# A change to a kernel

A Trainium2 kernel in raw Bass. Each change is traced through the code before it is run; then its result is given, and at the end why.

## The inputs

The reference program's inputs, by name, type and shape:

~~~text
L0_attn_X: float32 [4, 1024, 256]
L0_attn_Wq: float32 [256, 256]
L0_attn_Wk: float32 [256, 256]
L0_attn_Wv: float32 [256, 256]
L0_attn_Wo: float32 [256, 256]
L0_ffn_SU_ug: float32 [256]
L0_ffn_SU_dp: float32 [1024]
L0_ffn_Wscale_ug: float32 [2048]
L0_ffn_Wscale_dp: float32 [256]
L0_ffn_W_up: float32 [1024, 256]
L0_ffn_W_gate: float32 [1024, 256]
L0_ffn_W_down: float32 [256, 1024]
~~~

## The kernel

This version passes the check below. Parts that the changes do not touch are left out, as marked.

~~~python
import concourse.bass as bass
from concourse import mybir
from contextlib import ExitStack
F32 = mybir.dt.float32
F32R = mybir.dt.float32r
BF16 = mybir.dt.bfloat16
ALU = mybir.AluOpType
ACT = mybir.ActivationFunctionType
AX = mybir.AxisListType
P = 128
B, T, D, H, DH = (4, 1024, 256, 16, 16)
INTER = 1024
SCALE = DH ** (-0.5)
EPS = 1e-05
CH = 512
NTOK = B * T
NCHUNK = NTOK // CH
QC = T // CH
TPC = CH // P
DC = D // P
# ... lines 21 to 23 left out
NG = H // HG
NU = B * NG
# ... lines 26 to 34 left out
LAST = NCHUNK - 1
# ... lines 36 to 42 left out
STEPS = [(0, (0,)), (0, (1,)), (0, (2, 3))] + [(1, (j,)) for j in range(6)] + [(1, (6, 7))]
NS = len(STEPS)
C0_STEPS = sum(c == 0 for c, _ in STEPS)
first = lambda c, j: max(0, P * j - CH * c)
diagonal = lambda s: P * STEPS[s][1][0] >= CH * STEPS[s][0]
NDIAG = sum(diagonal(s) for s in range(NS))
DIAG_TO = [sum(diagonal(x) for x in range(s + 1)) for s in range(NS)]
def key_blocks(s):
    c, js = STEPS[s]
    at = 0
    for j in js:
        yield j, at, first(c, j), CH - first(c, j)
        at += CH - first(c, j)
WIDTH = [sum(b[3] for b in key_blocks(s)) for s in range(NS)]
nth_step = lambda u, s: NS * u + s
# ... lines 58 to 108 left out
NR = NS // 2
NROUND = NR * (NU + 1)
ROUND_TILES = 4
steps_at = lambda z: (z // NR - 1, 2 * (z % NR)) if z >= NR else None
tiles_at = lambda z: [(z // NR, ROUND_TILES * (z % NR) + k) for k in range(ROUND_TILES)] if z < NR * NU else []
round_of = lambda u, s: NR * (u + 1) + s // 2
PV_BANK = 7
LATE_HALVES = ((PV_BANK, slice(0, CH // 2)), (5, slice(CH // 2, CH)))
END = round_of(NU - 1, 0)
FIN = ((LAST - 1, slice(0, CH)), (LAST, slice(0, CH // 2)), (LAST, slice(CH // 2, CH)))
CHAIN = [{'load': -3, 'recip': -2, 'keep': -1, 'spread': 0, 'scale': 1, 'high': 2, 'low': 2, 'more': 3, 'piece': 5,
          'sum': 5, 'out': 6},
         {'load': 5, 'recip': 6, 'keep': 7, 'spread': 8, 'scale': 9, 'high': 10, 'low': 10, 'more': 11, 'piece': 12,
# ... lines 122 to 127 left out
for what, later in (('load', -2), ('recip', -1), ('keep', -1), ('spread', 0), ('scale', 1), ('high', 2), ('low', 2)):
    chain_at[END + later, what] = LAST - 1
for what, later in (('load', 1), ('recip', 1), ('keep', 2), ('spread', 2), ('scale', 2), ('high', 3), ('low', 3)):
# ... lines 131 to 133 left out
at = lambda z, what: chain_at.get((z, what))
# ... lines 135 to 141 left out
jobs_at = [[] for _ in range(NROUND)]
for v in range(NU):
    jobs_at[NR * v + 2].append(('rows', v, 0))
    jobs_at[NR * v + NR].append(('rows', v, 1))
for (z, what), ch in chain_at.items():
    if what == 'piece':
        jobs_at[z] += [('piece', ch, o) for o in range(DC)]
jobs_at[END + 2].append(('divide', LAST - 1, 0))
for o in range(DC):
    jobs_at[END + 3 + o].append(('piece', LAST - 1, o))
for z in range(NROUND):
    left = slots_at(z) - sum(j[0] == 'piece' for j in jobs_at[z])
# ... lines 154 to 160 left out
for z in range(NROUND - 1):
# ... lines 162 to 166 left out
job_round = {j: z for z in range(NROUND) for j in jobs_at[z]}
# ... lines 168 to 174 left out
    for bank in banks:
        holder[bank] = what
kept_open = False
for z in range(NROUND):
    if z == END + 2:
        give(('late heads', NU - 1, QC - 1), (LATE_HALVES[1][0],))
# ... lines 181 to 191 left out
    spare = [0, 1] if tiles else [4, KEPT] if z < NROUND - 1 else [KEPT, 4]
    ends_kept = kept_open or any(j[0] == 'down' for j in jobs)
    for m, j in enumerate(jobs):
# ... lines 195 to 197 left out
        if turn_of(j) not in bank_of:
            if j[0] == 'down' or (j[:2] != ('piece', LAST - 1) and (m == 0 or (not now and m == 3)) and not ends_kept):
# ... lines 200 to 217 left out
for o in range(DC):
    bank_of['piece', LAST, o, 1] = PAIR_A[o]
    give(('piece', LAST, o, 1), (PAIR_A[o],))
    bank_of['piece', LAST, o, 2] = LATE_HALVES[o][0]
# ... lines 222 to 228 left out
        sem = lambda name: ctx.enter_context(nc.semaphore(name))
# ... lines 230 to 263 left out
    for which, dst, lead, tail in ((0, q, DH, 0), (1, k, 0, IMAGES)):
# ... lines 265 to 320 left out
def hidden_low(pool, sh, n, ib):
    m = nth_hid(n, ib)
    pool.wait_ge(sh.hh_ok, m + 1)
    pool.tensor_tensor(sh.hid_lo[:, ib, :], sh.a_sb[:, m % NA, :], sh.hid_hi[:, ib, :].bitcast(F32),
                       op=ALU.subtract).then_inc(sh.hl_ok, 1)
# ... lines 326 to 328 left out
def first_block(nc, ps, io, scr, sh):
# ... lines 330 to 332 left out
    with ctx:
        sb = lambda name, shape, dt=F32: ctx.enter_context(nc.sbuf_tensor(name, shape, dt))
        sem = lambda name: ctx.enter_context(nc.semaphore(name))
# ... lines 336 to 436 left out
        def _(pool):
# ... lines 438 to 443 left out
            def rotate(c, which):
                pool.wait_ge(turned, 2 * c + which + 1)
                r = rot[which]
                pool.tensor_tensor(r[:, 0, 0, :], r[:, 0, 0, :], r[:, 0, 1, :], op=ALU.subtract)
                pool.tensor_tensor(r[:, 1, 0, :], r[:, 1, 0, :], r[:, 1, 1, :], op=ALU.add).then_inc(rot_ok[which], 1)
            def queries_low(c):
                pool.wait_ge(kind_hi_ok[0], c + 1)
                pool.wait_ge(rot_ok[0], c + 1)
                pool.tensor_tensor(kinds[0][:, 2:4, :], rot[0][:, :, 0, :], kinds[0][:, 0:2, :].bitcast(F32),
                                   op=ALU.subtract).then_inc(kind_lo_ok[0], 1)
            def fold_down(stage):
# ... lines 455 to 460 left out
                for o, op in ((0, ALU.add), (1, ALU.subtract)):
# ... lines 462 to 612 left out
        def _(act):
# ... lines 614 to 621 left out
            def take_xh(c):
# ... lines 623 to 629 left out
                act.copy(xh[c % 2][:, :, :], ps[:, bank:bank + 2, :]).then_inc(xh_ok, 1)
            def kinds_high(c, which):
# ... lines 632 to 634 left out
                act.copy(kinds[which][:, 0:2, :], rot[which][:, :, 0, :]).then_inc(kind_hi_ok[which], 1)
            def take_v(c, n):
# ... lines 637 to 639 left out
                act.copy(v_st[:, n], ps[:, pair_at['V', c] + n, :].rearrange(
# ... lines 641 to 660 left out
            act.copy(wqkv_hi[:, :, 0:2 * D], wqkv[:, :, 0:2 * D]).then_inc(wq_hi, 1)
# ... lines 662 to 666 left out
            act.copy(wqkv_hi[:, :, 2 * D:], wqkv[:, :, 2 * D:]).then_inc(wq_hi, 1)
            ups = lambda k, place: [j for j in jobs_in(k, place) if j[0] == 'up']
            def hidden_high(n, ib):
# ... lines 670 to 672 left out
                act.copy(sh.hid_hi[:, ib, :], sh.a_sb[:, nth_hid(n, ib) % NA, :]).then_inc(sh.hh_ok, 1)
# ... lines 674 to 705 left out
        def _(dve):
# ... lines 707 to 722 left out
            def take_xl(c):
                bank = pair_at['X', c]
                dve.wait_ge(xh_ok, c + 1)
                dve.tensor_tensor(xl[c % 2][:, :, :], ps[:, bank:bank + 2, :], xh[c % 2][:, :, :].bitcast(F32),
                                  op=ALU.subtract).then_inc(xl_ok, 1)
# ... lines 728 to 738 left out
            def kinds_low(c, which):
                dve.wait_ge(kind_hi_ok[which], c + 1)
                dve.tensor_tensor(kinds[which][:, 2:4, :], rot[which][:, :, 0, :], kinds[which][:, 0:2, :].bitcast(F32),
                                  op=ALU.subtract).then_inc(kind_lo_ok[which], 1)
            def fold_down_last():
                dve.wait_ge(d_fold, 2)
                src, dst = (wd[:, i].rearrange('p (a two b) n -> p a two b n', two=2, b=4) for i in range(2))
                for o, op in ((0, ALU.add), (1, ALU.subtract)):
                    last = dve.tensor_tensor(dst[:, :, o], src[:, :, 0], src[:, :, 1], op=op)
                last.then_inc(d_fold, 1)
            def weights_low(i):
                bank = pair_at['W', i]
                dve.wait_ge(w_hi, i + 1)
                if i < NUG:
                    for o in range(DC):
                        cols = slice(UG_PARTS[i] * PART, (UG_PARTS[i] + 1) * PART)
                        last = dve.scalar_tensor_tensor(sh.wug_lo[:, o, cols], ps[:, bank + o, :], su_ug_s[:, o:o + 1],
                                                        sh.wug_hi[:, o, cols].bitcast(F32), ALU.mult, ALU.subtract)
                else:
                    for k in range(4):
                        ib = 4 * (i - NUG) + k
                        last = dve.scalar_tensor_tensor(sh.wd_lo[:, ib, :], ps[:, bank + k // 2, k % 2 * D:(k % 2 + 1) * D],
                                                        su_dp_s[:, ib:ib + 1], sh.wd_hi[:, ib, :].bitcast(F32),
                                                        ALU.mult, ALU.subtract)
                last.then_inc(w_lo, 1)
            def weights_rest(part):
                cols = slice(0, 2 * D) if part == 0 else slice(2 * D, 3 * D)
                dve.wait_ge(wq_hi, part + 1)
                dve.tensor_tensor(wqkv_lo[:, :, cols], wqkv[:, :, cols], wqkv_hi[:, :, cols].bitcast(F32),
                                  op=ALU.subtract).then_inc(wq_ok, 1)
# ... lines 769 to 811 left out
def second_block(nc, ps, io, scr, sh):
# ... lines 813 to 816 left out
    with ctx:
        sb = lambda name, shape, dt=F32: ctx.enter_context(nc.sbuf_tensor(name, shape, dt))
        sem = lambda name: ctx.enter_context(nc.semaphore(name))
# ... lines 820 to 829 left out
        o_raw = [sb(f'o_raw{c}', [P, CH]) for c in range(QC)]
# ... lines 831 to 836 left out
        o_lo = sb('o_lo', [P, DC, CH], F32R)
        res = sb('res', [P, DC, CH])
        wo = res[:, :, 0:D]
        wo_end = res[:, 0, D:2 * D]
        end_hi = sb('end_hi', [P, D], F32R)
        end_lo = sb('end_lo', [P, D], F32R)
        to_rows = sb('to_rows', [P, P])
        fin_hi, fin_lo = (q_s[0][:, half, :, :] for half in range(2))
        late = lambda m: sh.late[:, DC * m:DC * (m + 1), :]
        weights_low = sh.wug_lo[:, :, :].rearrange('p d (s n) -> p (d s) n', n=CH)
        spread_of = lambda ch: late(2) if ch == LAST else spread[:, :, :]
        heads_of = lambda ch: late(3) if ch == LAST else late(4) if ch == LAST - 1 else o_in[:, :, :]
        high_of = lambda ch: weights_low[:, DC:2 * DC, :] if ch == LAST else o_hi[:, :, :]
        low_of = lambda ch: weights_low[:, 2 * DC:3 * DC, :] if ch == LAST else o_lo[:, :, :]
        rest = sh.late[:, 0:2 * DC, :].rearrange('p (s o) n -> p s o n', s=2)
        gate_of = lambda ch, o: (sh.y_sb[:, o, :] if ch == LAST else rest[:, 0, o, :] if ch == LAST - 1
                                 else spread[:, o, :])
        x_of = lambda ch, o: (rest[:, 1, o, :] if ch == LAST
                              else x_sb[:, 2 * o:2 * o + 2, :].rearrange('p t d -> p (t d)') if ch == LAST - 1
                              else o_in[:, o, :])
        res_of = lambda ch, o: spread[:, o, :] if ch == LAST else res[:, o, :]
        parts_of = lambda ch: ([(slice(0, P), slice(0, DC))] if ch < LAST - 1
                               else [(slice(0, rows_of(ch, o)), slice(o, o + 1)) for o in range(DC)])
        ones_set, wo_in, wo_high, wo_ok = (sem('ones1_set'), sem('wo_in'), sem('wo_high'), sem('wo_ok'))
        row_in = [[sem(f'row_in{c}{i}') for i in range(2)] for c in range(QC)]
        tile_ok, tile_read, high_ok, mt_ok, shift_ok = (
            sem('tile_ok'), sem('tile_read'), sem('high_ok'), sem('mt_ok'), sem('shift_ok'))
        scored, exp_ok, cut, pv_ok, o_taken = (
            sem('scored'), sem('exp_ok'), sem('cut'), sem('pv_ok'), sem('o_taken'))
        v_in, v_set = (sem('v_in'), sem('v_set'))
        o_out = [[sem(f'o_out{c}{i}') for i in range(2)] for c in range(QC)]
        x_in, xn_ok, xt_ok, xh_ok, xl_ok = (sem('xb_in'), sem('xbn_ok'), sem('xbt_ok'), sem('xbh_ok'), sem('xbl_ok'))
# ... lines 869 to 874 stand in the diff
        sums_ok, inverted, divided, fin_high, fin_low = (
            sem('sums_ok'), sem('inverted'), sem('divided'), sem('fin_high'), sem('fin_low'))
        last_ok = [sem(f'last_ok{i}') for i in range(2)]
        block = ctx.enter_context(nc.Block())
        pair_round = lambda n, ib: max(job_round.get((kind, n, ib), -1) for kind in ('gate', 'up'))
        ups = lambda z: [j for j in jobs_at[z] if j[0] in ('gate', 'up') and z == pair_round(*j[1:])
                         and (j[0] == 'up' or ('up', *j[1:]) not in jobs_at[z])] if z >= 0 else [
                             j for j in jobs_in(LAST, PLACES - 1) if j[0] == 'up']
        nth_x = lambda n: n - NEARLY - 1
        def heads_stored(eng, u, c):
            b, g = divmod(u, NG)
            eng.wait_ge(o_out[c][b % 2], 16 * (NG * (b // 2) + g + 1))
        end_bank = lambda m, o: bank_of['piece', LAST, o, m] if m else bank_of['piece', LAST - 1, o]
        def add_last_x(eng, m, o):
            cols = FIN[m][1]
            eng.wait_ge(gated_ok, DC * (LAST + m - 1) + o + 1)
            eng.wait_ge(rest_in, 48)
            eng.tensor_tensor(res_of(LAST, o)[:, cols], res_of(LAST, o)[:, cols], x_of(LAST, o)[:, cols],
                              op=ALU.add).then_inc(last_ok[m - 1], 1)
        @block.sync
        def _(eng):
            def load_unit(v, half):
                if v >= 2:
                    eng.wait_ge(scored, NPAIR * nth_step(v - 2, 6 if half == 0 else NS - 1) + NPAIR)
                load_qk(eng, scr, q_s[v % 2], k_s[v % 2], v, half, sh.qk_in[v % 2][half])
            def load_v(v):
                if v:
                    eng.wait_ge(v_set, v)
                b, g = divmod(v, NG)
                eng.dma_start(v_raw[:, :, :], scr['v'][b, g]).then_inc(v_in, 16)
            def load_rows(v, c):
                eng.wait_ge(shift_ok, QC * v + c + 1)
# ... lines 907 to 911 left out
            def store_heads(u, c):
                b, g = divmod(u, NG)
                eng.wait_ge(o_taken, QC * u + c + 1)
                eng.dma_start(scr['heads'][QC * b + c, g], o_raw[c][:, :]).then_inc(o_out[c][b % 2], 16)
# ... lines 916 to 919 left out
            def load_heads(ch):
                b, c = divmod(ch, QC)
                n = groups_of(ch)
                heads_stored(eng, NG * b + n - 1, c)
# ... lines 924 to 957 left out
            def load_more(ch):
                eng.wait_ge(scaled, ch + 1)
                eng.wait_ge(low, ch + 1)
# ... lines 961 to 967 left out
            def store_last(m, o):
                eng.wait_ge(last_ok[m - 1], o + 1)
                cols = FIN[m][1]
# ... lines 971 to 975 left out
            for z in range(NROUND):
# ... lines 977 to 981 left out
                if r == 0 and 2 <= v < NU:
                    load_unit(v, 1)
                if r == 1:
                    if 2 <= v < NU:
                        store_heads(v - 2, 1)
                    if v < NU:
# ... lines 988 to 995 left out
                if r == 2 and 1 <= v < NU:
                    store_heads(v - 1, 0)
                for n in range(NEARLY, LAST):
                    for o in range(DC):
                        if z == job_round.get(('down', n, o, QUARTERS - 1), NROUND) + 1:
# ... lines 1001 to 1003 left out
                if at(z, 'load') is not None:
                    load_heads(at(z, 'load'))
                if at(z, 'keep') is not None:
                    keep_inverse(at(z, 'keep'))
                if at(z, 'spread') is not None and z != END:
                    spread_inverse(at(z, 'spread'))
                if at(z, 'more') is not None:
                    load_more(at(z, 'more'))
                if at(z, 'out') is not None:
                    for o in range(DC):
                        store_out(at(z, 'out'), o)
                if r == 0 and v >= 1:
                    load_rows(v - 1, 1)
                if z == END:
                    spread_inverse(LAST - 1)
                    store_heads(NU - 2, 1)
                if r == 3 and v < NU:
                    load_rows(v, 0)
                    if 2 <= v + 1 < NU:
# ... lines 1023 to 1034 left out
        def _(pool):
# ... lines 1036 to 1051 left out
            def take_values(v):
                pool.wait_ge(v_in, 16 * (v + 1))
                if v >= 2:
                    pool.wait_ge(pv_ok, NS * (v - 1))
# ... lines 1056 to 1064 left out
            def low_part(ch):
                pool.wait_ge(high, ch + 1)
                pool.wait_ge(scaled, ch + 1)
                for rows, o in parts_of(ch):
                    last = pool.tensor_tensor(low_of(ch)[rows, o], heads_of(ch)[rows, o],
                                              high_of(ch)[rows, o].bitcast(F32), op=ALU.subtract)
                last.then_inc(low, 1)
# ... lines 1072 to 1074 left out
                    pool.wait_ge(rest_in, 48)
                else:
                    pool.wait_ge(more_in[ch % 2], 32 * (ch // 2 + 1))
                pool.tensor_tensor(res[:, o, :], res[:, o, :], x_of(ch, o), op=ALU.add).then_inc(res_ok, 1)
            def constants():
                pool.memset(q_s[1][:, :, :, :].bitcast(F32), 0.0)
                pool.memset(k_s[1][:, :, :, :].bitcast(F32), 1.0).then_inc(ones_set, 1)
                for i in range(2):
                    pool.memset(v_ones[i][:, :, :, :], 1.0)
                for which in range(2):
                    pool.wait_ge(sh.qk_out[which], 16 * 4 * NCHUNK)
                pool.memset(wo_end, 0.0).then_inc(zero_ok, 1)
                of_head = sh.ident[:, :].rearrange('p (h r) -> p h r', r=VW)[:, :, DH:DH + 1]
                pool.tensor_copy(to_rows[:, :].rearrange('p (h r) -> p h r', r=VW),
                                 of_head.to_broadcast([P, HG, VW])).then_inc(rows_ok, 1)
            for z in range(NROUND):
                v, r = divmod(z, NR)
                now = steps_at(z)
                if now:
                    for p in range(NPAIR):
                        cut_ahead(*now, p)
                for j in ups(z - 1):
                    hidden(pool, sh, *j[1:])
                    if z - 1 >= NR - 1:
                        hidden_high(*j[1:])
                if now:
                    cut_ahead(now[0], now[1] + 1, 0)
                for j in ups(z - 1):
                    hidden_low(pool, sh, *j[1:])
                if z == 0:
                    constants()
                if now:
# ... lines 1107 to 1113 stand in the diff
                if at(z, 'sum') is not None:
                    for o in range(DC):
# ... lines 1116 to 1121 stand in the diff
        def _(pe):
            def wait_banks(what):
                for kind, n, m, *p in before_of[what]:
                    if kind == 'scores':
                        pe.wait_ge(exp_ok, NPAIR * nth_step(n, m) + p[0] + 1)
                    elif kind == 'tile':
                        pe.wait_ge(tile_read, nth_tile(n, m) + 1)
                    elif kind == 'turn':
                        pe.wait_ge(xl_ok, DC * nth_x(n) + m + 1)
                    elif kind == 'gate':
                        pe.wait_ge(sh.a_ok, nth_hid(n, m) + 1)
                    elif kind == 'up':
                        pe.wait_ge(sh.u_ok, nth_hid(n, m) + 1)
                    elif kind == 'down':
                        pe.wait_ge(sh.y_ok, DC * n + m + 1)
                    elif kind == 'piece':
                        pe.wait_ge(gated_ok, DC * n + m + 1)
                    elif kind == 'divide':
                        pe.wait_ge(divided, n - LAST + 2)
                    else:
                        pe.wait_ge(shift_ok, QC * n + m + 1)
            def max_tile(v, k):
                i, part, w, pairs = TILES[k]
                banks = pair_of['tile', v, k]
                q, keys = (q_s[v % 2], k_s[v % 2])
                if k in (0, LOW_TILES):
                    pe.wait_ge(sh.qk_in[v % 2][int(k > 0)], 16 * QK_LOADS * (v // 2 + 1))
                wait_banks(('tile', v, k))
                masked = len(pairs) == 2
                for n, p in enumerate(pairs):
                    for e in range(2):
                        rows = slice(SLOT * e, SLOT * e + ROWS)
# ... lines 1154 to 1165 left out
            def scores(u, s, p):
                c, js = STEPS[s]
                banks = pair_of['scores', u, s, p]
                if p == 0 and s in (0, C0_STEPS):
# ... lines 1170 to 1178 left out
            def weigh(u, s):
# ... lines 1180 to 1185 left out
                if js[0] == 0 and QC * u + c:
                    pe.wait_ge(o_taken, QC * u + c)
                in_halves = u == NU - 1 and c == QC - 1
                if in_halves and js[0] == 0:
                    wait_banks(('late heads', u, c))
                for j, col, q0, w in key_blocks(s):
                    for bank, queries in LATE_HALVES if in_halves else ((PV_BANK, slice(0, CH)),):
                        lo = max(q0, queries.start)
                        ends = min(TPC * c + queries.stop // P, TB) - 1
                        for h in range(HG if lo < queries.stop else 0):
                            last = pe.matmul(ps[VW * h:VW * (h + 1), bank, lo:queries.stop], v_ones[u % 2][:, j, h, :],
                                             probs[:, nth_step(u, s) % 2, h // 2, h % 2,
                                                   col + lo - q0:col + queries.stop - q0],
                                             start=j == 0, stop=j == ends)
                last.then_inc(pv_ok, 1)
# ... lines 1201 to 1204 left out
                else:
                    pe.wait_ge(high_ok, v + 1)
                m = mx[:, v % 2, 0] if c == 0 else mx_high[:, v % 2]
                pe.transpose(ps[0:TPC * HG, bank_of['rows', v, c], 0:P], m.rearrange('p h t -> p (h t)'),
                             sh.ident[:, :]).then_inc(mt_ok, 1)
            def turn_x(n, d):
                wait_banks(('turn', n, d))
                pe.wait_ge(xn_ok, TPC * (nth_x(n) + 1))
                for t in range(TPC):
                    last = pe.transpose(ps[:, bank_of['turn', n, d], t * P:(t + 1) * P], x_sb[:, t, d * P:(d + 1) * P],
                                        sh.ident[:, :])
                last.then_inc(xt_ok, 1)
            def piece(ch, o, m=0):
                turn, queries = (('piece', ch, o, m), FIN[m][1]) if ch == LAST else (('piece', ch, o), slice(0, CH))
                if m < 2:
                    wait_banks(turn)
                else:
                    pe.wait_ge(o_taken, QC * (NU - 1) + m + 1)
                pe.wait_ge(high, ch + 1)
                pe.wait_ge(low, ch + 1)
                if ch == 0:
                    pe.wait_ge(wo_ok, 1)
                cols = slice(o * P, (o + 1) * P)
                whole = groups_of(ch) == NG
                terms = [(w, a, d) for d in range(DC)
                         for w, a in ((wo_hi, high_of(ch)), (wo_lo, high_of(ch)), (wo_hi, low_of(ch)))]
                for n, (w, a, d) in enumerate(terms):
                    rows = slice(0, rows_of(ch, d))
                    last = pe.matmul(ps[:, bank_of[turn], queries], w[rows, d, cols], a[rows, d, queries], start=n == 0,
                                     stop=whole and n == len(terms) - 1)
                if whole:
# ... lines 1236 to 1242 stand in the diff
                terms = ((end_hi, fin_hi), (end_lo, fin_hi), (end_hi, fin_lo))
                for n, (w, a) in enumerate(terms):
                    last = pe.matmul(ps[:, end_bank(m, o), queries], w[:, cols], a[:, c, queries], start=False,
                                     stop=n == len(terms) - 1)
                last.then_inc(piece_ok, 1)
            def sums_to_rows(m):
                ch, queries = FIN[m]
                wait_banks(('divide', ch, m))
                pe.wait_ge(o_taken, QC * (NU - 1) + m + 1)
                pe.wait_ge(rows_ok, 1)
                pe.matmul(ps[:, bank_of['divide', ch, m], queries], to_rows[:, :], o_raw[ch % QC][:, queries], start=True,
                          stop=True).then_inc(sums_ok, 1)
            def job(j):
                kind, n, m = turn_of(j)
                if kind == 'rows':
                    rows_up(n, m)
                elif kind == 'turn':
                    turn_x(n, m)
                elif kind == 'piece':
                    piece(n, m)
                elif kind == 'divide':
                    sums_to_rows(0)
                elif kind == 'down':
                    if j[3] == 0:
                        wait_banks(turn_of(j))
                    ffn_down(pe, ps, sh, bank_of[turn_of(j)], n, m, j[3])
                else:
                    wait_banks(j)
                    if m == 0 and nth_x(n) >= 0:
                        pe.wait_ge(xh_ok, DC * (nth_x(n) + 1))
                        pe.wait_ge(xl_ok, DC * (nth_x(n) + 1))
                    ffn_features(pe, ps, sh, bank_of[j], m, INTER if kind == 'gate' else 0,
                                 sh.gate_ok if kind == 'gate' else sh.up_ok)
            for z in range(NROUND):
                now, tiles = (steps_at(z), tiles_at(z))
                if now:
                    u, s = now
                    scores(u, s, 0)
                if tiles:
                    max_tile(*tiles[0])
                if now:
                    scores(u, s, 1)
                    if s:
                        weigh(u, s - 1)
                    elif u:
                        weigh(u - 1, NS - 1)
                for t in tiles[1:2]:
                    max_tile(*t)
                if now:
                    scores(u, s + 1, 0)
                    if not tiles:
# ... lines 1294 to 1299 stand in the diff
                            max_tile(*t)
                    job(j)
                if now and tiles:
                    scores(u, s + 1, 1)
                    for t in tiles[3:]:
# ... lines 1305 to 1322 stand in the diff
                w = WIDTH[s]
                n = nth_step(u, s)
                act.wait_ge(scored, NPAIR * n + p + 1)
                if n >= 2:
                    act.wait_ge(pv_ok, n - 1)
                bank = pair_of['scores', u, s, p][0]
                act.activation(probs[:, n % 2, p, :, 0:w], ps[:, bank:bank + 2, 0:w], ACT.Exp,
                               scale=SCALE).then_inc(exp_ok, 1)
            def take_shift(v, c):
                act.wait_ge(mt_ok, QC * v + c + 1)
                if v >= 2:
                    act.wait_ge(row_in[c][v % 2], 32 * (v // 2))
                act.mul(shift[:, v % 2, c, :], ps[0:TPC * HG, bank_of['rows', v, c], 0:P], -1.0).then_inc(shift_ok, 1)
            def normalise(n, t):
                if t == 0:
                    act.wait_ge(x_in, 16 * (nth_x(n) + 1))
                act.activation(x_sb[:, t, :], x_sb[:, t, :], ACT.Identity, bias=sh.shift_x[:, FFN_ORDER[n], t:t + 1],
                               scale=sh.rstd[:, FFN_ORDER[n], t:t + 1]).then_inc(xn_ok, 1)
            def normalise_at(z):
                for n in range(NEARLY + 1, NCHUNK):
                    for t in range(TPC):
                        if z == max(1, job_round['turn', n, 0] - TPC + t):
                            normalise(n, t)
            def take_xh(n, d):
                act.wait_ge(xt_ok, DC * nth_x(n) + d + 1)
                act.wait_ge(sh.gate_ok, IB * n)
                act.wait_ge(sh.up_ok, IB * n)
                act.copy(sh.xh[:, d, :], ps[:, bank_of['turn', n, d], :]).then_inc(xh_ok, 1)
# ... lines 1351 to 1359 stand in the diff
                    heads_stored(act, u - 1, c)
                act.copy(o_raw[c][:, :], ps[:, PV_BANK, :]).then_inc(o_taken, 1)
            def high_part(ch):
                act.wait_ge(scaled, ch + 1)
                act.copy(high_of(ch), heads_of(ch)).then_inc(high, 1)
            def end_high(m):
                ch, queries = FIN[m]
                act.wait_ge(divided, m + 1)
                act.copy(fin_hi[:, ch % QC, queries], o_raw[ch % QC][:, queries]).then_inc(fin_high, 1)
            def job(j):
                kind, n, m = turn_of(j)
                if kind == 'rows':
                    take_shift(n, m)
                elif kind == 'turn':
                    take_xh(n, m)
                elif kind == 'gate':
                    gate_tanh(act, ps, sh, bank_of[j], n, m)
                elif kind == 'up':
                    take_up(act, ps, sh, bank_of[j], n, m)
                elif kind == 'down' and ends_turn(j):
                    outer_tanh(act, ps, sh, bank_of['down', n, m], n, m)
            for z in range(NROUND):
                u, r = (z // NR - 1, z % NR)
                now = steps_at(z)
                if now and r == 2 and u < NU - 1:
                    take_heads(u, 0)
                if now:
                    for p in range(NPAIR):
                        exponentials(*now, p)
                if r == 0 and u >= 1:
                    take_heads(u - 1, 1)
                if at(z, 'high') is not None and at(z, 'high') < LAST - 1:
                    high_part(at(z, 'high'))
                if z < NR:
                    normalise_at(z)
                if z < NR:
                    for j in ups(z - 1):
                        hidden_high(*j[1:])
                if now:
                    exponentials(now[0], now[1] + 1, 0)
                for j in jobs_at[z]:
                    job(j)
                if now:
                    exponentials(now[0], now[1] + 1, 1)
                if z == NR - 1:
                    act.wait_ge(wo_in, 16)
                    act.copy(wo_hi[:, :, :], wo)
                    act.wait_ge(end_in, 16 * HG)
# ... lines 1408 to 1414 stand in the diff
        def _(dve):
            def read_tile(v, k):
                i, part, w, pairs = TILES[k]
                banks = pair_of['tile', v, k]
                kind = 0 if i < TPC else 1 + part
                if k == 0 and v >= 2:
                    dve.wait_ge(mt_ok, QC * (v - 1))
                dve.wait_ge(tile_ok, nth_tile(v, k) + 1)
                if part == i // TPC and len(pairs) == 1:
                    for e in range(2):
                        h = NPAIR * e + pairs[0]
                        part_of = ps[:, banks[e], 0:w]
                        last = dve.tensor_tensor_reduce(part_of, part_of, sh.tri[:, CH - w:CH], 1.0, LOWEST,
                                                        ALU.add, ALU.max, mx[:, v % 2, kind, h, i % TPC:i % TPC + 1])
                else:
                    n = len(pairs)
                    out = mx[:, v % 2, kind, :, i % TPC].rearrange('p (e x) -> p e x', e=2)
                    last = dve.tensor_reduce(out[:, :, pairs[0]:pairs[0] + n],
                                             ps[:, banks[0]:banks[0] + 2, 0:n * w].rearrange('p e (x k) -> p e x k', x=n),
                                             axis=AX.X, op=ALU.max)
                last.then_inc(tile_read, 1)
                if k == NT - 1:
                    dve.wait_ge(tile_read, nth_tile(v, k) + 1)
                    dve.tensor_tensor(mx_high[:, v % 2], mx[:, v % 2, 1], mx[:, v % 2, 2],
                                      op=ALU.max).then_inc(high_ok, 1)
            def take_xl(n, d):
                dve.wait_ge(xh_ok, DC * nth_x(n) + d + 1)
                dve.tensor_tensor(sh.xl[:, d, :], ps[:, bank_of['turn', n, d], :], sh.xh[:, d, :].bitcast(F32),
                                  op=ALU.subtract).then_inc(xl_ok, 1)
            def invert(ch):
                dve.wait_ge(sums_in[ch % 2], 16 * (ch // 2 + 1))
                if ch >= 2:
# ... lines 1447 to 1449 left out
            def gate_piece(ch, o):
# ... lines 1451 to 1455 left out
                if ch:
                    dve.wait_ge(res_out[o], 16 * ch)
                dve.scalar_tensor_tensor(res_of(ch, o), ps[:, bank_of['piece', ch, o], :], sh.half_down[:, o:o + 1],
                                         gate_of(ch, o), ALU.mult, ALU.mult).then_inc(gated_ok, 1)
            def gate_last(m, o):
                cols = FIN[m][1]
                dve.wait_ge(piece_ok, DC * (LAST + m - 1) + o + 1)
                dve.wait_ge(rest_in, 48)
                dve.wait_ge(sh.y_ok, DC * NCHUNK)
                dve.scalar_tensor_tensor(res_of(LAST, o)[:, cols], ps[:, end_bank(m, o), cols],
                                         sh.half_down[:, o:o + 1], gate_of(LAST, o)[:, cols], ALU.mult,
                                         ALU.mult).then_inc(gated_ok, 1)
            def scale_heads(ch):
                dve.wait_ge(heads_in[ch % 2], 16 * DC * (ch // 2 + 1))
                dve.wait_ge(spread_in[ch % 2], 16 * DC * (ch // 2 + 1))
                for rows, o in parts_of(ch):
                    last = dve.tensor_tensor(heads_of(ch)[rows, o], heads_of(ch)[rows, o], spread_of(ch)[rows, o],
                                             op=ALU.mult)
                last.then_inc(scaled, 1)
            def high_part(ch):
                dve.wait_ge(scaled, ch + 1)
                if ch == LAST - 1:
                    dve.wait_ge(piece_ok, DC * ch)
                for rows, o in parts_of(ch):
                    last = dve.tensor_copy(high_of(ch)[rows, o], heads_of(ch)[rows, o])
                last.then_inc(high, 1)
            def low_part(ch):
                dve.wait_ge(low, ch)
                dve.wait_ge(high, ch + 1)
                dve.wait_ge(scaled, ch + 1)
                for rows, o in parts_of(ch):
# ... lines 1487 to 1497 stand in the diff
                dve.wait_ge(sums_ok, m + 1)
                dve.reciprocal(of_rows, of_rows).then_inc(inverted, 1)
                dve.wait_ge(inverted, m + 1)
                heads = o_raw[ch % QC][:, queries]
                dve.tensor_tensor(heads, heads, of_rows, op=ALU.mult).then_inc(divided, 1)
            def end_high(m):
                ch, queries = FIN[m]
                dve.wait_ge(divided, m + 1)
                dve.tensor_copy(fin_hi[:, ch % QC, queries], o_raw[ch % QC][:, queries]).then_inc(fin_high, 1)
            def end_low(m):
                ch, queries = FIN[m]
                dve.wait_ge(fin_high, m + 1)
                dve.wait_ge(divided, m + 1)
                dve.tensor_tensor(fin_lo[:, ch % QC, queries], o_raw[ch % QC][:, queries],
                                  fin_hi[:, ch % QC, queries].bitcast(F32), op=ALU.subtract).then_inc(fin_low, 1)
            def job(j):
                kind, n, m = turn_of(j)
                if kind == 'turn':
                    take_xl(n, m)
                elif kind == 'gate':
                    gated_part(dve, ps, sh, bank_of[j], n, m)
                elif kind == 'down' and ends_turn(j):
                    outer_gate(dve, ps, sh, bank_of['down', n, m], n, m)
                elif kind == 'piece' and n < LAST - 1:
                    gate_piece(n, m)
                elif kind == 'divide':
                    divide(0)
            for z in range(NROUND):
                tiles = tiles_at(z)
                jobs = jobs_at[z]
                ahead = 3 if steps_at(z) else 2
                early = len(jobs) if steps_at(z) else len(jobs) // 2
# ... lines 1530 to 1538 stand in the diff
                    read_tile(*t)
                for j in jobs[early:]:
                    job(j)
                if z == NR - 1:
                    dve.wait_ge(wo_high, 1)
                    dve.tensor_tensor(wo_lo[:, :, :], wo, wo_hi[:, :, :].bitcast(F32), op=ALU.subtract)
                    dve.tensor_tensor(end_lo[:, :], wo_end, end_hi[:, :].bitcast(F32), op=ALU.subtract).then_inc(wo_ok, 1)
                if at(z, 'recip') is not None and at(z, 'recip') < LAST:
                    invert(at(z, 'recip'))
                if z == END + 3:
                    end_high(0)
                    end_low(0)
# ... lines 1551 to 1562 stand in the diff
                    gate_last(m, o)
            for o in range(DC):
                add_last_x(dve, 2, o)
def build(nc, io):
    scr = {
        'qk': nc.dram_tensor('scr_qk', (2, B, QC, IMAGES, NG, 2, NPAIR, CH), F32).ap(),
        'v': nc.dram_tensor('scr_v', (B, NG, P, TB, HG * DH), F32).ap(),
        'gate': nc.dram_tensor('scr_gate', (NCHUNK, DC, P, CH), F32).ap(),
        'heads': nc.dram_tensor('scr_heads', (NCHUNK, NG, P, CH), F32).ap(),
        'inv': nc.dram_tensor('scr_inv', (NCHUNK, H, CH), F32).ap(),
    }
    with nc.psum_tensor('ps', [P, 8, CH], F32) as ps:
        with ExitStack() as ctx:
            sh = Shared(nc, ctx)
            first_block(nc, ps, io, scr, sh)
            second_block(nc, ps, io, scr, sh)
def kernel(L0_attn_X, L0_attn_Wq, L0_attn_Wk, L0_attn_Wv, L0_attn_Wo, L0_ffn_SU_ug, L0_ffn_SU_dp, L0_ffn_Wscale_ug,
           L0_ffn_Wscale_dp, L0_ffn_W_up, L0_ffn_W_gate, L0_ffn_W_down):
    import numpy as np
    import concourse.bacc as bacc
    from concourse.bass_utils import run_bass_kernel_spmd
    lay = lambda a: np.ascontiguousarray(np.asarray(a))
    columns = lambda v: lay(np.asarray(v).reshape(-1, P).T)
    x = lay(L0_attn_X).reshape(NTOK, D)
    had = np.ones((1, 1), np.float32)
    while had.shape[0] < P:
        had = np.block([[had, had], [had, -had]])
    theta = np.float32(10000.0) ** (np.float32(-2.0) * np.arange(DH // 2, dtype=np.float32) / np.float32(DH))
    angles = np.arange(T, dtype=np.float32)[:, None] * theta[None, :].astype(np.float32)
    cos, sin = (np.tile(f(angles).astype(np.float32).T, (H, 1)) for f in (np.cos, np.sin))
    order = np.arange(P).reshape(NG, NPAIR, 2, DH // 2).transpose(3, 0, 2, 1).ravel()
# ... lines 1594 to 1614 left out
~~~

## The check

Each version is built for the chip and then run in the instruction-level simulator with its race detector on. The run must end, and the outputs must be finite and agree with the reference within bounds. A version can fail by a data race, a semaphore race, a deadlock, NaN or inf, wrong values, a read of memory that it has not written, or a refusal by the build. The simulator fills memory that was never written with NaN and refuses most reads of bytes that still belong to an earlier tile. The race detector takes semaphore waits and drains, with what follows from them, as order. Queue order serves between TensorE's matmuls and transposes, except in the row-tile case below; on another engine it does not order a compute instruction's write after an earlier compute instruction's read, whatever the distance. It also counts as data races, when nothing orders them, two engines on one PSUM bank and 32-partition quadrant, reads included; two matmuls from different row tiles of one tiling mode into one bank and quadrant; and two Pool instructions in which different Q7 cores both read or both write the same 16 partitions, the cores being counted from each operand's start partition. A wait on an engine's compute instruction covers its earlier compute instructions. Most reads of SBUF or PSUM bytes last written under another tensor's name are refused, padding included.

## Change 1, to the kernel above

~~~diff
--- before.py
+++ after.py
@@ -869,6 +869,7 @@
         sums_in, heads_in, spread_in, more_in, inv_out = (
             [sem(f'{name}{i}') for i in range(2)] for name in ('sums_in', 'heads_in', 'spread_in', 'more_in', 'inv_out'))
         inv_ok, scaled, high, low = (sem('inv_ok'), sem('scaled'), sem('o_high'), sem('o_low'))
+        early_low = sem('early_low')
         piece_ok, gated_ok, res_ok = (sem('piece_ok'), sem('gated_ok'), sem('res_ok'))
         res_out = [sem(f'res_out{o}') for o in range(DC)]
         zero_ok, end_in, rows_ok, rest_in = (sem('zero_ok'), sem('end_in'), sem('rows_ok'), sem('rest_in'))
@@ -1107,7 +1108,7 @@
                     cut_ahead(now[0], now[1] + 1, 1)
                 if r == 2 and v < NU:
                     take_values(v)
-                if at(z, 'low') is not None and at(z, 'low') < LAST:
+                if at(z, 'low') is not None and at(z, 'low') < LAST - 1:
                     low_part(at(z, 'low'))
                 if at(z, 'scale') is not None and at(z, 'scale') < LAST:
                     scale_heads(at(z, 'scale'))
@@ -1116,6 +1117,10 @@
                         add_x(at(z, 'sum'), o)
             for o in range(DC):
                 add_x(LAST - 1, o)
+            pool.wait_ge(fin_high, 2)
+            pool.wait_ge(divided, 2)
+            pool.tensor_tensor(fin_lo[:, LAST % QC, FIN[1][1]], o_raw[LAST % QC][:, FIN[1][1]],
+                               fin_hi[:, LAST % QC, FIN[1][1]].bitcast(F32), op=ALU.subtract).then_inc(early_low, 1)
             for o in range(DC):
                 add_last_x(pool, 1, o)
         @block.tensor
@@ -1236,7 +1241,10 @@
                     last.then_inc(piece_ok, 1)
             def end_piece(m, o):
                 pe.wait_ge(fin_high, m + 1)
-                pe.wait_ge(fin_low, m + 1)
+                if m == 1:
+                    pe.wait_ge(early_low, 1)
+                else:
+                    pe.wait_ge(fin_low, 1 + m // 2)
                 ch, queries = FIN[m]
                 c = ch % QC
                 cols = slice(o * P, (o + 1) * P)
@@ -1294,6 +1302,8 @@
                         scores(u, s + 1, 1)
                     for t in tiles[2:3]:
                         max_tile(*t)
+                if z == NROUND - 1:
+                    end_piece(0, 0)
                 for m, j in enumerate(jobs_at[z]):
                     if not now and m == len(jobs_at[z]) // 2:
                         for t in tiles[2:]:
@@ -1305,18 +1315,18 @@
                         max_tile(*t)
                 if now:
                     weigh(u, s)
-            for o in range(DC):
-                end_piece(0, o)
+            end_piece(0, 1)
             sums_to_rows(1)
             weigh(NU - 1, NS - 1)
             piece(LAST, 0, 1)
             sums_to_rows(2)
             piece(LAST, 1, 1)
+            piece(LAST, 0, 2)
             for o in range(DC):
-                piece(LAST, o, 2)
-            for m in (1, 2):
-                for o in range(DC):
-                    end_piece(m, o)
+                end_piece(1, o)
+            piece(LAST, 1, 2)
+            for o in range(DC):
+                end_piece(2, o)
         @block.scalar
         def _(act):
             def exponentials(u, s, p):
@@ -1351,9 +1361,12 @@
             def hidden_high(n, ib):
                 wait_hidden(act, sh, n, ib)
                 act.copy(sh.hid_hi[:, ib, :], sh.a_sb[:, nth_hid(n, ib) % NA, :]).then_inc(sh.hh_ok, 1)
-            def take_last_heads():
-                act.wait_ge(pv_ok, NS * NU)
-                act.copy(o_raw[1][:, FIN[2][1]], ps[:, LATE_HALVES[1][0], FIN[2][1]]).then_inc(o_taken, 1)
+            def take_last_heads(m):
+                act.wait_ge(pv_ok, NS * NU - 2 + m)
+                bank, queries = LATE_HALVES[m - 1]
+                if m == 1:
+                    heads_stored(act, NU - 2, 1)
+                act.copy(o_raw[1][:, queries], ps[:, bank, queries]).then_inc(o_taken, 1)
             def take_heads(u, c):
                 act.wait_ge(pv_ok, NS * u + (C0_STEPS if c == 0 else NS))
                 if u:
@@ -1408,7 +1421,8 @@
                     act.copy(end_hi[:, :], wo_end).then_inc(wo_high, 1)
                 if z >= NR:
                     normalise_at(z)
-            take_last_heads()
+            for m in (1, 2):
+                take_last_heads(m)
             for m in (1, 2):
                 end_high(m)
         @block.vector
@@ -1487,11 +1501,10 @@
                     last = dve.tensor_tensor(low_of(ch)[rows, o], heads_of(ch)[rows, o],
                                              high_of(ch)[rows, o].bitcast(F32), op=ALU.subtract)
                 last.then_inc(low, 1)
-            def take_heads(m):
-                ch, queries = FIN[m]
-                dve.wait_ge(pv_ok, NS * (NU - 1) + (C0_STEPS if m == 0 else NS - 1))
-                heads_stored(dve, NU - 2, ch % QC)
-                dve.tensor_copy(o_raw[ch % QC][:, queries], ps[:, PV_BANK, queries]).then_inc(o_taken, 1)
+            def take_heads():
+                dve.wait_ge(pv_ok, NS * (NU - 1) + C0_STEPS)
+                heads_stored(dve, NU - 2, 0)
+                dve.tensor_copy(o_raw[0][:, :], ps[:, PV_BANK, :]).then_inc(o_taken, 1)
             def divide(m):
                 ch, queries = FIN[m]
                 of_rows = ps[:, bank_of['divide', ch, m], queries]
@@ -1530,9 +1543,10 @@
                 for t in tiles[:ahead]:
                     read_tile(*t)
                 if z == END + 2:
-                    take_heads(0)
+                    take_heads()
+                    high_part(LAST - 1)
                     invert(LAST)
-                    high_part(LAST - 1)
+                    low_part(LAST - 1)
                 for j in jobs[:early]:
                     job(j)
                 for t in tiles[ahead:]:
@@ -1551,12 +1565,10 @@
                     scale_heads(LAST)
                     high_part(LAST)
                     low_part(LAST)
-            take_heads(1)
             for o in range(DC):
                 gate_piece(LAST - 1, o)
             divide(1)
             divide(2)
-            end_low(1)
             end_low(2)
             for m in (1, 2):
                 for o in range(DC):
~~~

### Trace

1. Hunks in order.
 - New semaphore `early_low`.
 - Pool: `low_part` is limited to chunks below LAST - 1.
 - Pool tail: a subtract writes `fin_lo[:, 1, 0:256]`.
 - `end_piece`: m == 1 waits on `early_low`, the others on `fin_low >= 1 + m // 2`.
 - PE: `end_piece(0, 0)` moves into the last round, before its jobs.
 - PE tail: `end_piece(1, o)` moves between `piece(LAST, 0, 2)` and `piece(LAST, 1, 2)`.
 - ACT: `take_last_heads(m)` for m = 1, 2, reading banks 7 and 5 into `o_raw[1]` and incrementing `o_taken`.
 - DVE: `take_heads` only for chunk 6; at END + 2 `high_part(6)`, `invert(7)`, `low_part(6)`; the tail loses `take_heads(1)` and `end_low(1)`.

2. Numbers. `ps[VW * h:...]` with 32-row starts gives VW 32 and HG 4, so NG = 4, NU = 16. NS = 10, NR = 5, C0_STEPS = 3, NROUND = 85, END = 80, the last round is 84 = END + 4, LAST = 7. FIN[0] is chunk 6, FIN[1] chunk 7 columns 0:256, FIN[2] chunk 7 columns 256:512.

3. `low` across engines. Can the Pool and DVE increments be confused? Pool brings `low` to 6 with chunk 5. DVE `low_part(6)` opens with `dve.wait_ge(low, ch)`, that is 6, then makes 7; `low_part(7)` waits for 7 and makes 8. The increments are strictly ordered.

4. Data of `low_part(6)`. It writes `o_lo`. The earlier writer is Pool's chunk 5, covered by `low >= 6`. The earlier readers are PE's pieces of chunk 5; `high_part(6)` on the same queue waits `piece_ok >= DC * ch` = 12, and pieces 0 to 5 give exactly 12. Its inputs: `scaled >= 7` covers Pool's `scale_heads(6)` on `late(4)`, and `high >= 7` covers the preceding DVE copy, which matters because DVE queue order alone does not make a read after a write safe. Operands start at partition 0, so no quadrant mismatch arises.

5. What did Pool lose with its removed block? It waited for `high` and `scaled`. Pool's later work on chunk 6 is `add_x(6, o)`; its body is partly left out, but the visible `rest_in` wait stands, and it does not touch `o_lo`. The consumers, `load_more(6)` and `piece(6, o)`, still wait `low >= 7`. Does DVE stall? `scaled >= 7` comes from Pool at END + 1, as `high_part(6)` already needed. `invert(7)` now follows `high_part(6)`, and neither feeds the other. The new `low_part(6)` needs only facts already met, so DVE then reaches its jobs, including `divide(0)`.

6. `end_piece(0, 0)` in round 84. `jobs_at[END + 3 + o]` puts `piece(6, 0)` in round 83 and `piece(6, 1)` in round 84, so the partial sum in its bank exists, with `start` given there. It waits `fin_high >= 1` and `fin_low >= 1`, made by DVE at z == END + 3 = 83 from `divided >= 1`, made by the divide job of round 82. DVE therefore needs nothing from PE's round 84. `end_piece(0, 1)` comes after the loop, hence after `piece(6, 1)`. Is `piece_ok` order kept? Chunk 6's own pieces do not increment unless `whole`; `end_piece` is what completes them, so 13 and 14 mean chunk 6, o = 0 and 1. `gate_piece(6, o)` waits for exactly these.

7. Bank 7 in ACT. `take_last_heads(1)` waits `pv_ok >= 160 - 2 + 1` = 159, that is, through `weigh(15, 8)`. For columns 0:256, `ends = min(4 + 2, 8) - 1` = 5; key block 5 is step 8, and step 9 has q0 = 256, so no head is written there. The half is complete, and bank 7 is not written by `weigh(15, 9)`. m = 2 waits for 160 and reads bank 5. The next PE write into bank 7 is `piece(7, 0, 2)`, which waits `o_taken >= 33`; bank 5's is `piece(7, 1, 2)`, same value. So no bank conflict there.

8. `o_taken`. DVE makes 31; `weigh(15, 3)` waits `QC * 15 + 1` = 31 before its increment, so `pv_ok >= 159` orders ACT's 32 after it. ACT then makes 33. `sums_to_rows(1)` waits 32, `sums_to_rows(2)` 33. Only one order of increments is possible.

9. Overwrite of `o_raw[1]`. Unit 14's store reads it. m = 1 calls `heads_stored(act, NU - 2, 1)`; m = 2 carries no such wait, yet follows m = 1 on the same sequencer, whose DMA wait has already passed. DVE's in-place divide waits `sums_ok`, which PE gives only after `o_taken` and after its own read of those columns. Columns 0:256 and 256:512 are disjoint.

10. Pool's early low part. Inputs: `divided >= 2` covers `o_raw[1][:, 0:256]`; `fin_high >= 2` covers ACT's `end_high(1)`. `fin_high` goes 1 by DVE, and ACT's 2 follows `divided >= 2`, which DVE issues after `end_high(0)`; one order. The target is the second half of `q_s[0]`, last used by unit 14's scores; `divided >= 2` comes through `sums_ok >= 2` on PE, past those matmuls. `end_low(0)` wrote another column slab, index 0. Both operands lie in SBUF and all start at partition 0, so Pool cores keep to their own partitions.

11. `fin_low` values. `end_low(0)` makes 1, `end_low(2)` makes 2. `end_piece(0)` waits 1 + 0 = 1; `end_piece(2)` waits 1 + 1 = 2. These match, and m = 1 uses `early_low` at 1 instead.

12. Is there a cycle in the tail? PE: `end_piece(0, 1)`, then `sums_to_rows(1)` needing ACT's 32 (`pv_ok` 159 comes from round 84). `weigh(15, 9)` gives 160, ACT makes 33, `sums_to_rows(2)` runs. DVE passes `gate_piece(6, o)`, `divide(1)`, `divide(2)`. ACT `end_high(1)` follows `divide(1)`; Pool, past `add_x(6, o)` fed by `gate_piece`, subtracts; `end_piece(1, o)` runs. `end_low(2)` precedes `gate_last(1, o)` on DVE but needs only `divided` 3 and ACT's `fin_high` 3, neither behind `end_piece(1)`. `wait_banks` for the divide banks depends on omitted lines; the relative order of those holders is unaltered.

13. The moved `end_piece(1, o)` accumulates into `PAIR_A[o]`, opened by `piece(7, o, 1)`, both issued earlier. `piece(7, 1, 2)` uses bank 5, so its `start` clears other bits: the Trainium skill's PSUM page limits the clear to one 2 KiB bank. `piece_ok` stays 15, 16 for m = 1 and 17, 18 for m = 2, as `gate_last` expects.

14. Weighing. No fault is established on the printed lines. The riskiest new access is Pool's write into `fin_lo` and its reader; `pool.wait_ge(fin_high, 2)`, `pool.wait_ge(divided, 2)` and `pe.wait_ge(early_low, 1)` close it. The remaining doubt lies in omitted bank assignments. The forecast is a pass.

Verdict before the run: it passes the check (chance of passing: 84 in 100).

### Result

The version passed the check. It also gave the right result on a Trainium2 chip.

## Why change 1 passed

A near version failed with a semaphore race:

~~~text
SemaphoreRace: DVE (I-11326) increments semaphore 221:fin_low from 2 to 3 and is not ordered after PE (I-8774)'s wait for it >= 2, which can be met by Pool (I-3987) (incremented it to 2) and also by this update: on hardware the wait may pass after either.
~~~

From that version to this one:

~~~diff
--- before.py
+++ after.py
@@ -870,4 +870,5 @@
             [sem(f'{name}{i}') for i in range(2)] for name in ('sums_in', 'heads_in', 'spread_in', 'more_in', 'inv_out'))
         inv_ok, scaled, high, low = (sem('inv_ok'), sem('scaled'), sem('o_high'), sem('o_low'))
+        early_low = sem('early_low')
         piece_ok, gated_ok, res_ok = (sem('piece_ok'), sem('gated_ok'), sem('res_ok'))
         res_out = [sem(f'res_out{o}') for o in range(DC)]
@@ -1120,5 +1121,5 @@
             pool.wait_ge(divided, 2)
             pool.tensor_tensor(fin_lo[:, LAST % QC, FIN[1][1]], o_raw[LAST % QC][:, FIN[1][1]],
-                               fin_hi[:, LAST % QC, FIN[1][1]].bitcast(F32), op=ALU.subtract).then_inc(fin_low, 1)
+                               fin_hi[:, LAST % QC, FIN[1][1]].bitcast(F32), op=ALU.subtract).then_inc(early_low, 1)
             for o in range(DC):
                 add_last_x(pool, 1, o)
@@ -1241,5 +1242,8 @@
             def end_piece(m, o):
                 pe.wait_ge(fin_high, m + 1)
-                pe.wait_ge(fin_low, m + 1)
+                if m == 1:
+                    pe.wait_ge(early_low, 1)
+                else:
+                    pe.wait_ge(fin_low, 1 + m // 2)
                 ch, queries = FIN[m]
                 c = ch % QC
~~~

The easiest place to break is the handover of `fin_lo[:, LAST % QC, FIN[1][1]]` from Pool to `end_piece(1, o)`. DVE's `end_low(2)` writes the other half of that slab, and nothing holds it behind PE's wait in `end_piece(1, o)`. It needs `fin_high >= 3` and `divided >= 3`. These follow from `sums_to_rows(2)`, which PE issues before `end_piece(1, o)`, and from ACT's `end_high(2)`. DVE runs `end_low(2)` before its first `gate_last(1, o)`.

In the near version Pool and `end_low(2)` both incremented `fin_low`, and PE waited `m + 1` = 2. The message names that wait, met by Pool's increment to 2, and DVE's unordered update from 2 to 3. With DVE first, the count would reach 2 while Pool's half was unwritten. That order is not the one run, and no chip run of the near version is shown.

Here Pool increments `early_low`, and PE waits `pe.wait_ge(early_low, 1)`, which only Pool can meet. `fin_low` keeps DVE's increments alone: 1 from `end_low(0)`, 2 from `end_low(2)`, matching `1 + m // 2` for m = 0 and 2. The deciding rule comes from the message: a wait must not be satisfiable by a different, unordered increment.

The trace in hindsight. Steps 11 and 12 decided it: `early_low` serves m = 1 alone, and `end_low(2)` depends on nothing "behind `end_piece(1)`", nor on Pool's subtract, which is exactly why a shared count would race. Step 14 names the same wait as the riskiest place.

Step 5 lists `load_more(6)` as a consumer while the printed chain entries of chunk 6 hold no `more`.

Step 6 rests on left-out lines where it says `gate_piece(6, o)` "waits for exactly these". Step 13 takes `PAIR_A` to be apart from banks 5 and 7, though its definition is not printed. Step 12 leaves the holders behind `wait_banks` open, as it says. For the checked run, the pass settles the doubt over bank assignments; the chip result is reported separately as right.

To carry over. When one producer of a counted semaphore moves to another engine, list every increment that could reach each waited value, and check that any other increment is ordered after that wait or after the increments that the wait counts, or goes to a separate semaphore.
